# A change to a kernel

A Trainium2 kernel in raw Bass. Each change is traced through the code before it is run; then its result is given, and at the end why.

## The inputs

From the reference program:

~~~python
kernel_name = 'mk_decoder_postln_d2_seqx_r2_1117a1'
~~~

The reference program's inputs, by name, type and shape:

~~~text
x: float32 [8, 100, 512]
ctx_1024: float32 [8, 722, 512]
mask_BxS2_ik0: int32 [8, 722]
L0_attn_lmlg: float32 [512]
L0_attn_theta: float32 [512]
L0_attn_last_conv_init: float32 [512]
L0_xattn_Wq: float32 [512, 512]
L0_xattn_bq: float32 [512]
L0_xattn_Wk: float32 [512, 512]
L0_xattn_bk: float32 [512]
L0_xattn_Wv: float32 [512, 512]
L0_xattn_bv: float32 [512]
L0_xattn_Wo: float32 [512, 512]
L0_xattn_bo: float32 [512]
L0_ffn_U1: float32 [512, 128]
L0_ffn_V1: float32 [128, 2048]
L0_ffn_b1: float32 [2048]
L0_ffn_U2: float32 [2048, 128]
L0_ffn_V2: float32 [128, 512]
L0_ffn_b2: float32 [512]
L1_attn_Wq: float32 [512, 512]
L1_attn_Wk: float32 [512, 512]
L1_attn_Wv: float32 [512, 512]
L1_attn_Wo: float32 [512, 512]
L1_attn_gn_weight: float32 [512]
L1_attn_gn_bias: float32 [512]
L1_xattn_Wq: float32 [512, 512]
L1_xattn_Wkv: float32 [512, 1024]
L1_xattn_Wproj: float32 [512, 512]
L1_xattn_bproj: float32 [512]
L1_ffn_w1_w: float32 [2048, 512]
L1_ffn_w1_s: float32 [2048]
L1_ffn_w2_w: float32 [2048, 512]
L1_ffn_w2_s: float32 [2048]
L1_ffn_h1_w: float32 [2048, 2048]
L1_ffn_h1_s: float32 [2048]
L1_ffn_h2_w: float32 [2048, 2048]
L1_ffn_h2_s: float32 [2048]
L1_ffn_w3_w: float32 [512, 2048]
L1_ffn_w3_s: float32 [512]
~~~

## The kernel

This version passes the check below. Parts that the changes do not touch are left out, as marked.

~~~python
import concourse.bass as bass
from concourse import mybir
from contextlib import ExitStack
from collections import namedtuple
NB, T, D = 8, 100, 512
KEYS = 722
H, HD = 16, 32
P = 128
C = D // P
TOK = NB * T
HALF = TOK // 2
G = H // C
# ... lines 13 to 17 left out
KA = 512
# ... lines 19 to 25 left out
STACK = 3 * HD
# ... lines 27 to 50 left out
PAIRS = H // 2
# ... lines 52 to 60 left out
def decoder_kernel(nc, d):
    fp32, f32r, i32 = mybir.dt.float32, mybir.dt.float32r, mybir.dt.int32
    ACT, ALU, AX = mybir.ActivationFunctionType, mybir.AluOpType, mybir.AxisListType
    top = [-(-nc.sbuf_base // 64) * 64]
    LIMIT = nc.sbuf_usable_end
    def at(name, shape, dt):
        n = 4
        for x in shape[1:]:
            n *= x
        t = nc.alloc_sbuf_tensor_at(name, shape, dt, offset=top[0])
        top[0] += -(-n // 32) * 32
        assert top[0] <= LIMIT, (name, top[0], LIMIT)
        return t
# ... lines 74 to 76 left out
    with ctx:
# ... lines 78 to 90 left out
        mhalf = at("mhalf", [P, H], fp32)
# ... lines 92 to 94 left out
        resid = at("resid", [T, 2, D], fp32)
        rows = at("rows", [T, D], fp32)
        phase_at = top[0]
        wkv_at = top[0]
        wk, wv = pair("wk", [P, C, D]), pair("wv", [P, C, D])
        wqo_at = top[0]
        wqo = pair("wqo", [P, C, D])
        craw_at = top[0]
        ctx_raw = at("ctx_raw", [P, 2, KEYS], fp32)
# ... lines 104 to 109 stand in the diff
        conv_at = top[0]
        top[0] = kT_at
        ctx_more = at("ctx_more", [P, 2, KEYS], fp32)
        top[0] = conv_at
        kS = at("kS", [P, 2, G, KEYS], f32r)
# ... lines 115 to 121 stand in the diff
        mask_raw, maskb = at("mask_raw", [NB, KEYS], i32), at("maskb", [NB, KEYS], fp32)
        top[0] = raw_at + 4 * BLK
        rinv, lows = at("rinv", [P, C, T], fp32), at("lows", [P, C, T], fp32)
        top[0] = y_at + 4 * D
        oT_hi = at("oT_hi", [P, C, T], f32r)
        top[0] = resid_at + 4 * D
        oT = Pair(oT_hi, at("oT_lo", [P, C, T], f32r))
        top[0] = shared_end
# ... lines 130 to 133 left out
        top[0] = conv_at
# ... lines 135 to 139 left out
        top[0] = shared_end
        acc = at("acc", [P, C, TOK], fp32)
        top[0] = wkv_at
        v1, u2 = pair("v1", [P, FF]), pair("u2", [P, M, RANK])
        assert top[0] <= wqo_at
        top[0] = cT_at
# ... lines 146 to 148 left out
        top[0] = vv_at
        f_act, f_g = at("f_act", [P, 4, HALF], fp32), pair("f_g", [P, 4, HALF])
        assert top[0] <= kT_at
        top[0] = wkv_at
# ... lines 153 to 155 left out
        top[0] = wqo_at
# ... lines 157 to 161 left out
        top[0] = cT_at
# ... lines 163 to 166 left out
        top[0] = vv_at
# ... lines 168 to 173 left out
        top[0] = kT_at
        rk, rv = pair("rk", [P, C, D]), pair("rv", [P, C, D])
        cosx, sinx = at("cosx", [P, 2, HALF], fp32), at("sinx", [P, 2, HALF], fp32)
        top[0] = shared_end
# ... lines 178 to 182 left out
        k_dram = nc.dram_tensor("k_parts", (2, P, 2, KEYS), fp32, kind="Internal").ap()
        mask_dram = nc.dram_tensor("mask_bias", (NB, KEYS), fp32, kind="Internal").ap()
        def ps(name, n):
            return ctx.enter_context(nc.psum_tensor(name, [P, n], fp32))
        psS = [ps("psS0", 2 * KA), ps("psS1", 2 * KA)]
        psT = ps("psT", 2 * KA)
        psO = ps("psO", KA)
        psJ = ps("psJ", KA)
# ... lines 191 to 196 stand in the diff
        st_view = [t[:, :].rearrange("p (i n) -> p i n", i=2)[:, :, 0:HK * T] for t in st_bank]
        bank4b = [psT[:, 0:KA], psT[:, KA:2 * KA], psO[:, :], psJ[:, :]]
        consts_in, conv_in, x_in, small_ready = sem("consts_in"), sem("conv_in"), sem("x_in"), sem("small_ready")
# ... lines 200 to 202 left out
        ln_in, ln_y, ln_stat, ln_mv = sem("ln_in"), sem("ln_y"), sem("ln_stat"), sem("ln_mv")
        ln_eps, ln_rstd, ln_x = sem("ln_eps"), sem("ln_rstd"), sem("ln_x")
        tx_mm, tx_hi, tx_lo = sem("tx_mm"), sem("tx_hi"), sem("tx_lo")
        conv_done = sem("conv_done")
        out_done = sem("out_done")
# ... lines 208 to 216 stand in the diff
                         "v_lo s_mm decayed p_hi p_lo pv_mm g_sum g_mean g_dev g_sq g_sum2 g_eps g_root g_norm to_mm "
                         "o_affine o_hi o_lo")
        E = sems("ffn1_", "blk_used w_mm silu gated g_hi g_lo m_mm act conv_hi conv_lo")
        rows_in, apart = sem("rows_in"), sem("apart")
        def wait(eng, s, v):
            if isinstance(v, int) and v <= 0:
                return
            eng.wait_ge(s, v)
        def wait_apart(eng, s, v):
            wait(eng, s, v)
            if not isinstance(v, int):
                eng.sem_inc(apart, 1)
        def block_parts(name, i, w):
# ... lines 230 to 232 left out
            src = raw[:, n % 2, 0:wide]
            if len(w.hi.shape) == 2:
                sl = slice(wide * i, wide * (i + 1))
                return w.hi[:, sl], w.lo[:, sl], src
            k = wide // w.hi.shape[-1]
            sl = slice(k * i, k * (i + 1))
            return w.hi[:, sl, :], w.lo[:, sl, :], src.rearrange("p (a b) -> p a b", a=k)
# ... lines 240 to 245 stand in the diff
            nc.tensor.matmul(out, st[0], mv_[1], start=False, stop=False)
            return nc.tensor.matmul(out, st[1], mv_[0], start=False, stop=last)
        def col(name, c):
# ... lines 249 to 253 left out
        def _(sp):
            def blocks(name, k0, k):
                for i in range(k0, k0 + k):
# ... lines 257 to 267 stand in the diff
            def keys_out(L, b, g, i):
                k0, kn = HALVES[i]
# ... lines 270 to 288 stand in the diff
                    sp.wait_ge(A.q_lo, 2 * C * L + u + 1)
                    sp.dma_start(q_dram[:, :, m, h * HALF:(h + 1) * HALF].rearrange("x p t -> p x t"),
                                 qst[:, u % 2, :, :].bitcast(fp32)).then_inc((A.q_out0, A.q_out1)[h], 16)
            def queries_in(L, b, g):
                wait_apart(sp, A.st_mm, H * (b + NB * L) + G * (g + 1) - H)
                for r, x in enumerate((0, 0, 1)):
                    sp.dma_start(qS[HD * r:HD * (r + 1), G * g:G * (g + 1), :].bitcast(fp32),
                                 q_dram[x, :, g, bass.ds(b * T, T)].rearrange("(j p) t -> p j t", j=G))\
                      .then_inc((A.qs_in0, A.qs_in1, A.qs_in2, A.qs_in3)[g], 16)
# ... lines 298 to 333 stand in the diff
                with nc.sync.Fori(0, NB - 1) as b:
                    batch(b, False)
                batch(NB - 1, True)
            def row(n, k):
                sp.dma_start(rows[:, :], d[n][:, :].broadcast_to([T, D])).then_inc(rows_in, 16)
# ... lines 339 to 347 stand in the diff
            sp.dma_start(mask_raw[:, :], d["mask"]).then_inc(A.mask_in, 16)
            blocks("wv0", 0, 2)
            blocks("wq0", 0, 2)
            sp.wait_ge(A.mask_done, 1)
            sp.dma_start(mask_dram[:, :], maskb[:, :]).then_inc(A.mask_out, 16)
            keys_out(0, 0, 0, 0)
            keys_out(0, 0, 0, 1)
# ... lines 355 to 357 left out
            sp.wait_ge(A.o_scaled, NB)
            for n, k in (("u1", 1), ("v1", 2), ("u2", 2), ("v2", 1), ("rq", 2)):
                blocks(n, 0, k)
            sp.wait_ge(A.resid_done, NB)
# ... lines 362 to 365 left out
            sp.wait_ge(F.acc_mm, 2 * M)
            for t, n in ((ctab, "cos"), (stab, "sin"), (rotm, "rotm"), (decay, "decay")):
# ... lines 368 to 374 stand in the diff
            for n in ("wk1", "wv1", "wq1"):
                blocks(n, 0, 2)
            keys_out(1, 0, 0, 0)
            keys_out(1, 0, 0, 1)
# ... lines 379 to 381 left out
            sp.wait_ge(A.o_scaled, 2 * NB)
            with nc.sync.Fori(0, FFN_PAIRS) as i:
                for e in range(2):
                    sp.wait_ge(w_split, 2 * i + (BLOCKS["w12"] + e - 1))
                    sp.dma_start(raw[:, e, :], d["ffn"][bass.ds(2 * i + e, 1)].rearrange("a p n -> (a p) n"))\
                      .then_inc(raw_in[e], 16)
            for b in range(NB):
                sp.wait_ge(ln_x, LN_LAST + b + 1)
# ... lines 390 to 392 left out
        def _(pool):
            def split_lo(name, i, w):
                n = BLOCKS[name] + i
                hi, lo, src = block_parts(name, i, w)
                pool.wait_ge(w_hi, n + 1)
# ... lines 398 to 405 stand in the diff
                nc.gpsimd.tensor_tensor(pT[:, h % 4, :, T:2 * T], p[:, h % 2, :].rearrange("p (k t) -> p k t", k=NKC),
                                        pT[:, h % 4, :, 0:T], ALU.subtract).then_inc(A.pt_lo, 1)
            def low_values(L, b):
                B = b + NB * L
                wait_apart(pool, A.u_done, PAIRS * B + PAIRS)
                wait_apart(pool, A.pt_lo, H * B + H)
                for j in range(G):
                    r = HD * (1 + j % 2)
                    wait_apart(pool, A.x_done, G * B + j)
                    nc.gpsimd.tensor_copy(lows[HD * j:HD * (j + 1), :, :], heads_sum[r:r + HD, j:H:G, :])                      .then_inc(A.x_done, 1)
                wait_apart(pool, A.x_done, G * B + G)
            def pads(n):
                nc.gpsimd.memset(vv[:, :, :, 2 * HD:3 * HD].bitcast(fp32), 1.0).then_inc(A.pads, 1)
                pool.wait_ge(A.pads, n + 1)
                nc.gpsimd.memset(kS[STACK:TROWS, :, :, :].bitcast(fp32), 1.0).then_inc(A.pads, 1)
                nc.gpsimd.memset(qS[STACK:TROWS, :, :].bitcast(fp32), 1.0).then_inc(A.pads, 1)
                pool.wait_ge(A.pads, n + 3)
            def root(n, s):
                wait_apart(pool, ln_mv, n + 1)
                nc.gpsimd.tensor_scalar(veps[:, s, :], mv[:, s, 1:2], EPS, None, ALU.add).then_inc(ln_eps, 1)
                wait_apart(pool, ln_eps, n + 1)
                nc.gpsimd.tensor_tensor(rstd[:, s, :], veps[:, s, :], mhalf[0:T, 0:1], ALU.pow).then_inc(ln_rstd, 1)
            def add_bias(L, b, s, n, done):
                wait_apart(pool, ln_y, n - (0 if s is None else 1))
                s = s or 0
                nc.gpsimd.tensor_tensor(resid[:, s, :], x_res[:, b, :], rows[:, :], ALU.add).then_inc(done, 1)
            def attention(L, base):
                def batch(b, last, first=False):
# ... lines 434 to 442 stand in the diff
                    low_values(L, b)
                pool.wait_ge(rows_in, 16 + 32 * L)
                batch(0, False, first=True)
# ... lines 446 to 448 left out
                root(base + NB - 1, 0)
# ... lines 450 to 453 left out
            nc.gpsimd.memset(nmx[:, :, :], 1.0).then_inc(A.pads, 1)
# ... lines 455 to 458 left out
            pool.wait_ge(A.mask_in, 16)
            nc.gpsimd.tensor_scalar(maskb[:, :], mask_raw[:, :], 0.0, MASKED, ALU.is_equal, ALU.mult)\
              .then_inc(A.mask_done, 1)
# ... lines 462 to 471 left out
            nc.gpsimd.memset(kS[STACK:STACK + 1, :, :, :].bitcast(fp32), 0.0).then_inc(A.pads, 1)
# ... lines 473 to 487 left out
            def rope_sum(u):
# ... lines 489 to 491 left out
                nc.gpsimd.tensor_tensor(qk[u // (2 * C)][:, m, h * HALF:(h + 1) * HALF], cosx[:, u % 2, :],
                                        sinx[:, u % 2, :], ALU.add).then_inc(R.rope, 1)
# ... lines 494 to 538 left out
            pool.wait_ge(ln_in, LN_RET + NB)
# ... lines 540 to 555 left out
        def _(act):
            def transposed_hi(n, b):
                act.wait_ge(tx_mm, n + 1)
                nc.scalar.activation(xT.hi[:, :, b * T:(b + 1) * T],
                                     tx_bank[n % 4][:, 0:C * T].rearrange("p (c t) -> p c t", c=C), ACT.Copy)\
                  .then_inc(tx_hi, 1)
            def weights_hi(name, i, w):
                n = BLOCKS[name] + i
                hi, _, src = block_parts(name, i, w)
# ... lines 565 to 581 stand in the diff
                    act.wait_ge(A.q_mm, n + 1)
                    if u >= 2:
                        act.wait_ge((A.q_out0, A.q_out1)[u % 2], 16 * (n // 2))
                    dst, src = qst[:, u % 2, 0, :], bank4[u % 4][:, 0:HALF]
                    if L == 0:
                        nc.scalar.activation(dst, src, ACT.Identity, bias=col("bq", u // 2)).then_inc(A.q_hi, 1)
                    else:
                        nc.scalar.activation(dst, src, ACT.Copy).then_inc(A.q_hi, 1)
            def keys_hi(L, b, g, i):
                n = 8 * (b + NB * L) + 2 * g + i
                k0, kn = HALVES[i]
                act.wait_ge(A.k_mm, n + 1)
                wait(act, (A.kd_out0, A.kd_out1)[i], 16 * (C * (b + NB * L) + g))
                dst = kst[:, i, 0, 0:kn]
                if L == 0:
                    nc.scalar.activation(dst, psJ[:, 0:kn], ACT.Identity, bias=col("bk", g)).then_inc(A.k_hi, 1)
                else:
                    nc.scalar.activation(dst, psJ[:, 0:kn], ACT.Copy).then_inc(A.k_hi, 1)
            def values_hi(L, b, j):
                B = b + NB * L
                act.wait_ge(A.v_mm, NKC * B + j + 1)
                if j == 0:
                    wait(act, A.pv_mm, PAIRS * B)
                n = key_rows(j)
                nc.scalar.activation(values_at(vv, n, j, 0),
                                     v_bank[j][0:n, 0:D].rearrange("p (r e c) -> p r e c", e=2, c=HD), ACT.Copy)\
                  .then_inc(A.v_hi, 1)
            def attention(L):
                def probs(b, h):
                    B, e = b + NB * L, h % 2
                    act.wait_ge(A.st_mm, H * B + h + 1)
                    wait(act, A.pt_lo, H * B + h - 1)
                    nc.scalar.activation(p[:, e, :].rearrange("p (i n) -> p i n", i=2), st_view[e], ACT.Exp,
                                         scale=SCALE).then_inc(A.exped, 1)
                def probs_hi(b, h):
                    B, e = b + NB * L, h % 2
                    if e == 0:
                        wait(act, A.pv_mm, PAIRS * B + h // 2 - 1)
                    nc.scalar.activation(pT[:, h % 4, :, 0:T].rearrange("p (i k) t -> p i k t", i=2),
                                         st_view[e].rearrange("p i (k t) -> p i k t", k=HK), ACT.Exp, scale=SCALE)\
                      .then_inc(A.pt_hi, 1)
                def max_rows(b, t):
                    act.wait_ge(A.t_mm, PAIRS * (b + NB * L) + t + 1)
# ... lines 625 to 634 stand in the diff
                    cp.then_inc(A.z_done, 1)
                def batch(b, last):
                    for t in range(PAIRS):
# ... lines 638 to 651 left out
                        else:
                            if t < PAIRS - 1:
                                max_rows(b, t + 1)
                            probs(b, 2 * t + 1)
                            probs_hi(b, 2 * t + 1)
                    if not last:
# ... lines 658 to 664 stand in the diff
                        keys_hi(L, b + 1, 2, 0)
                    act.wait_ge(A.o_biased if L == 0 else A.o_scaled, b + 1 + (NB if L else 0))
                    nc.scalar.activation(oT.hi[:, :, :], oraw[:, :, :], ACT.Copy).then_inc(A.o_hi, 1)
# ... lines 668 to 695 left out
            for b in range(NB):
                act.wait_ge(ln_in, LN_CONV + b + 1)
                wait(act, ln_x, LN_CONV + b - 1)
                nc.scalar.activation(y[:, b % 2, :], ln_bank[b % 2][0:T, :], ACT.Copy).then_inc(ln_y, 1)
# ... lines 700 to 713 left out
            act.wait_ge(ln_in, LN_ATT0 + NB)
# ... lines 715 to 724 left out
            for u in range(2 * M):
                act.wait_ge(F.h_mm, u + 1)
                wait(act, F.h_lo, u - 3)
# ... lines 728 to 737 left out
            for u in range(R_UNITS):
                m, h = u // 2 % C, u % 2
                act.wait_ge(R.q_mm, u + 1)
                nc.scalar.activation(qk[u // (2 * C)][:, m, h * HALF:(h + 1) * HALF], bank4[u % 4][:, 0:HALF],
                                     ACT.Copy).then_inc(R.q_raw, 1)
            def operands_hi(b):
                ts = bass.ds(b * T, T)
                wait_apart(act, R.v_mm, b)
                nc.scalar.activation(xb.hi[:, :, :], xT.hi[:, :, ts], ACT.Copy)
                nc.scalar.activation(xb.lo[:, :, :], xT.lo[:, :, ts], ACT.Copy).then_inc(R.x_ready, 1)
# ... lines 748 to 752 left out
                nc.scalar.activation(kb.hi[:, :, :], qk[1][:, :, ts], ACT.Copy).then_inc(R.kb_hi, 1)
            def probs_hi(b, g):
                act.wait_ge(R.decayed, C * b + g + 1)
                wait(act, R.pv_mm, C * b + g - 1)
                nc.scalar.activation(pb.hi[:, g % 2, :], p_raw[:, g % 2, :], ACT.Copy).then_inc(R.p_hi, 1)
            def ffn_hi(i, e):
                act.wait_ge(raw_in[e], 16 * i + 16 * (BLOCKS["w12"] // 2 + 1))
                nc.scalar.activation(fw.hi[:, e, :], raw[:, e, :], ACT.Copy).then_inc(w_hi, 1)
            def retention_values_hi(b):
                act.wait_ge(R.v_mm, b + 1)
                wait(act, R.pv_mm, C * b)
                nc.scalar.activation(vb.hi[:, :], psT[0:T, 0:D], ACT.Copy).then_inc(R.v_hi, 1)
# ... lines 765 to 837 left out
            for stage, (name, steps, func) in enumerate((("h1s", M, ACT.Gelu), ("h2s", M, ACT.Gelu),
                                                         ("w3s", C, ACT.Copy))):
                if stage:
                    act.wait_ge(E.m_mm, 2 * M * stage)
                    act.wait_ge(E.act, 2 * M * stage)
                    for k in range(M):
                        nc.scalar.activation(hid.hi[:, k, :], h_act[:, k, :], ACT.Copy).then_inc(E.conv_hi, 1)
# ... lines 845 to 865 left out
        def _(dve):
# ... lines 867 to 871 left out
            def norm_stats(n, s, src):
                nc.vector.bn_stats(stats[:, s, :], src).then_inc(ln_stat, 1)
                wait_apart(dve, ln_stat, n + 1)
                nc.vector.bn_aggr(mv[:, s, :], stats[:, s, :]).then_inc(ln_mv, 1)
            def norm_apply(n, s, src, b):
                dve.wait_ge(ln_rstd, n + 1)
                nc.vector.tensor_scalar(x_res[:, b, :], src,
                                        mv[:, s, 0:1], rstd[:, s, :], ALU.subtract, ALU.mult).then_inc(ln_x, 1)
            def transposed_lo(n, b):
                dve.wait_ge(tx_hi, n + 1)
                sl = slice(b * T, (b + 1) * T)
                nc.vector.tensor_tensor(xT.lo[:, :, sl],
                                        tx_bank[n % 4][:, 0:C * T].rearrange("p (c t) -> p c t", c=C),
                                        xT.hi[:, :, sl], ALU.subtract).then_inc(tx_lo, 1)
            def keys_lo(L, b, g, i):
                kn = HALVES[i][1]
                dve.wait_ge(A.k_hi, 8 * (b + NB * L) + 2 * g + i + 1)
                hi, lo = kst[:, i, 0, 0:kn], kst[:, i, 1, 0:kn]
                if L == 0:
                    nc.vector.scalar_tensor_tensor(lo, psJ[:, 0:kn], col("bk", g), hi, ALU.add, ALU.subtract)\
                      .then_inc(A.k_lo, 1)
                else:
                    nc.vector.tensor_tensor(lo, psJ[:, 0:kn], hi, ALU.subtract).then_inc(A.k_lo, 1)
            def queries_lo(L):
                for u in range(2 * C):
                    dve.wait_ge(A.q_hi, 2 * C * L + u + 1)
                    hi, lo, src = qst[:, u % 2, 0, :], qst[:, u % 2, 1, :], bank4[u % 4][:, 0:HALF]
                    if L == 0:
                        nc.vector.scalar_tensor_tensor(lo, src, col("bq", u // 2), hi, ALU.add, ALU.subtract)\
                          .then_inc(A.q_lo, 1)
                    else:
                        nc.vector.tensor_tensor(lo, src, hi, ALU.subtract).then_inc(A.q_lo, 1)
            def values_lo(L, b, j):
                dve.wait_ge(A.v_hi, NKC * (b + NB * L) + j + 1)
                n = key_rows(j)
                nc.vector.tensor_tensor(values_at(vv, n, j, 1),
                                        v_bank[j][0:n, 0:D].rearrange("p (r e c) -> p r e c", e=2, c=HD),
# ... lines 909 to 916 stand in the diff
                    wait_apart(dve, A.s_mm, H * (b + NB * L) + h + 1)
                    nc.vector.tensor_reduce(nraw[:, h % 2:h % 2 + 1], psS[0][0:T, 0:KEYS], AX.X, ALU.max, negate=True)\
                      .then_inc(A.maxed, 1)
# ... lines 920 to 939 stand in the diff
                    dve.wait_ge(A.x_done, G * B + G)
                    nc.vector.tensor_tensor(oraw[:, :, :], oraw[:, :, :], lows[:, :, :], ALU.add).then_inc(A.o_sum, 1)
                    dve.wait_ge(A.o_sum, B + 1)
                    dve.wait_ge(A.r_done, B + 1)
                    nc.vector.tensor_tensor(oraw[:, :, :], oraw[:, :, :], rinv[:, :, :], ALU.mult).then_inc(A.o_scaled, 1)
                    if L == 0:
                        dve.wait_ge(A.o_scaled, B + 1)
# ... lines 947 to 952 stand in the diff
                        if t >= 2:
# ... lines 954 to 959 stand in the diff
                            keys_lo(L, b, *KEYS_AT[t])
                        if t in NEXT_KEYS_AT and not last:
# ... lines 962 to 968 stand in the diff
                    heads_out(b, PAIRS - 2)
                    heads_out(b, PAIRS - 1)
# ... lines 971 to 984 left out
                    dve.wait_ge(A.o_hi, B + 1)
                    nc.vector.tensor_tensor(oT.lo[:, :, :], oraw[:, :, :], oT.hi[:, :, :], ALU.subtract)\
                      .then_inc(A.o_lo, 1)
# ... lines 988 to 998 stand in the diff
                max_parts(0, 0)
                batch(0, False, first=True)
# ... lines 1001 to 1006 stand in the diff
            MAGIC = 1.5 * 2.0 ** 23
            def reduce_angle(x, n):
                chain(nc.vector.tensor_scalar(n, x, 1.0 / 6.283185307179586, MAGIC, ALU.mult, ALU.add))
                chain(nc.vector.tensor_scalar(n, n, -MAGIC, None, ALU.add))
                for part in TWO_PI:
                    chain(nc.vector.scalar_tensor_tensor(x, n, -part, x, ALU.mult, ALU.add))
# ... lines 1013 to 1016 left out
            chain(nc.vector.tensor_tensor(dec[:, :, :], kvec[:, :, :],
                                          e1[:, :].unsqueeze(2).to_broadcast([P, C, TAPS]), ALU.mult))
            assert link[0] == CH_DEC
            chain(nc.vector.tensor_tensor(ang[:, :, :], kvec[:, :, :],
                                          th[:, :].unsqueeze(2).to_broadcast([P, C, TAPS]), ALU.mult))
# ... lines 1022 to 1036 left out
            for k in range(1, NB):
                for c in range(C):
                    dve.wait_ge(conv_done, C * (k - 1) + c + 1)
                    nc.vector.scalar_tensor_tensor(acc[:, c, k * T:TOK], cin[:, c, 0:TOK - k * T], taps[:, c, k:k + 1],
                                                   acc[:, c, k * T:TOK], ALU.mult, ALU.add).then_inc(conv_done, 1)
# ... lines 1042 to 1051 left out
            for b in range(NB):
                dve.wait_ge(ln_y, LN_CONV + b + 1)
# ... lines 1054 to 1065 left out
            def norm(n, b, s, src, other):
                dve.wait_ge(ln_in, n + 1)
                dve.wait_ge(ln_x, n - 1 if s is not None else n)
                s = s or 0
                nc.vector.tensor_tensor(y[:, s, :], src, other, ALU.add).then_inc(ln_y, 1)
                dve.wait_ge(ln_y, n + 1)
# ... lines 1072 to 1089 left out
            for u in range(2 * M):
                dve.wait_ge(F.h_act, u + 1)
                wait(dve, F.acc_mm, u - 3)
# ... lines 1093 to 1104 left out
            for u in range(R_UNITS):
                dve.wait_ge(R.rot_mm, u + 1)
                wait(dve, R.rope, u - 1)
# ... lines 1108 to 1124 left out
            def retention_dve(b, cur=True, prev=True, before=True, after=True):
# ... lines 1126 to 1169 left out
                if cur:
                    dve.wait_ge(R.pv_mm, C * b + C)
                    nc.vector.tensor_reduce(gsum[:, :], heads(psO[0:T, 0:D]), AX.X, ALU.add).then_inc(R.g_sum, 1)
                    dve.wait_ge(R.g_sum, b + 1)
                    nc.vector.tensor_scalar(gneg[:, :], gsum[:, :], -1.0 / HD, None, ALU.mult).then_inc(R.g_mean, 1)
# ... lines 1175 to 1187 left out
            dve.wait_ge(ln_in, LN_RET + NB)
# ... lines 1189 to 1210 left out
            def gate_parts(i, q):
# ... lines 1212 to 1215 left out
                nc.vector.tensor_tensor(hid.lo[sl], gated[:, q % 2, :], hid.hi[sl], ALU.subtract).then_inc(E.g_lo, 1)
# ... lines 1217 to 1229 left out
        def _(pe):
            def keys(L, b, g, i, weights=None):
                B = b + NB * L
                k0, kn = HALVES[i]
                wait(pe, A.k_lo, 8 * B + 2 * g + i)
                if g == 0 and i == 0 and not weights:
                    pe.wait_ge(A.ctx_even, 2 * B + 2)
                    pe.wait_ge(A.ctx_odd, 2 * B + 2)
                for c in range(C):
                    if weights:
                        pe.wait_ge(w_split, BLOCKS[weights] + c // 2 + 1)
                        pe.wait_ge((A.ctx_even, A.ctx_odd)[c % 2], 2 * B + c // 2 + 1)
# ... lines 1242 to 1244 left out
                mm.then_inc(A.k_mm, 1)
            def values(L, b, j):
                B = b + NB * L
                if j < 2:
                    wait(pe, A.pt_hi, H * B - 1)
                elif j < 4:
                    wait(pe, A.pt_hi, H * B)
                else:
                    pe.wait_ge(A.v_lo, NKC * B + j - 3)
# ... lines 1254 to 1257 left out
                mm.then_inc(A.v_mm, 1)
            def transpose_x(n, b):
                pe.wait_ge(ln_x, n + 1)
                wait(pe, tx_lo, n - 3)
# ... lines 1262 to 1265 left out
            def queries(L, w):
                for u in range(2 * C):
                    m, h = u // 2, u % 2
                    wait(pe, A.q_lo, 2 * C * L + u - 3)
# ... lines 1270 to 1272 left out
                                   (xT.hi[:, c, tk], xT.lo[:, c, tk]), c == 0, c == C - 1)
                    mm.then_inc(A.q_mm, 1)
            def attention(L, base):
# ... lines 1276 to 1284 stand in the diff
                        if k0 and h % 2 == 0:
                            wait(pe, A.rows_set, PAIRS * B + h // 2)
                        mm = nc.tensor.matmul(psS[0][0:T, k0:k0 + kn], qS[0:SROWS, h, :],
                                              kS[0:SROWS, g % 2, j, k0:k0 + kn], start=True, stop=True)
                    mm.then_inc(A.s_mm, 1)
                def max_turned(b, t):
                    pe.wait_ge(A.nm, PAIRS * (b + NB * L) + t + 1)
                    for e in range(2):
                        mm = nc.tensor.transpose(psS[0][0:3, KEYS + e * T:KEYS + (e + 1) * T], nmx[:, e, :],
                                                 ident[0:T, 0:T])
                    mm.then_inc(A.t_mm, 1)
                def scores_turned(b, h):
                    B = b + NB * L
                    g, j = divmod(h, G)
                    if h % 2 == 0:
                        pe.wait_ge(A.rows_set, PAIRS * B + h // 2 + 1)
                    if h < 2:
                        pe.wait_ge(A.v_lo, NKC * (B + 1))
                    wait(pe, A.pt_hi, H * B + h - 1)
# ... lines 1304 to 1308 left out
                    mm.then_inc(A.st_mm, 1)
                def weighted(b, h):
                    B, t, e = b + NB * L, h // 2, h % 2
                    pe.wait_ge(A.pt_lo, H * B + h + 1)
                    if e == 0:
                        wait(pe, A.u_done, PAIRS * B + t)
                    if h == 0:
                        wait(pe, ln_y, base + b)
# ... lines 1317 to 1322 left out
                def batch(b, last):
# ... lines 1324 to 1360 left out
                    pe.wait_ge(A.o_lo, b + 1 + (NB if L else 0))
                    pe.wait_ge(A.u_done, PAIRS * (b + NB * L) + PAIRS)
# ... lines 1363 to 1365 left out
                    mm.then_inc(ln_in, 1)
# ... lines 1367 to 1382 left out
            for b in range(NB):
                if b == 0:
                    pe.wait_ge(conv_done, C * (NB + 1))
                wait(pe, ln_y, LN_CONV + b - 1)
# ... lines 1387 to 1647 left out
~~~

## The check

Each version is built for the chip and then run in the instruction-level simulator with its race detector on. The run must end, and the outputs must be finite and agree with the reference within bounds. A version can fail by a data race, a semaphore race, a deadlock, NaN or inf, wrong values, a read of memory that it has not written, or a refusal by the build. The simulator fills memory that was never written with NaN and refuses most reads of bytes that still belong to an earlier tile.

## Change 1, to the kernel above

~~~diff
--- before.py
+++ after.py
@@ -104,6 +104,9 @@
         cT_at = top[0]
         cT = pair("cT", [P, C, KEYS])
         vv_at = top[0]
+        top[0] = cT_at + 4 * C * KEYS
+        ctx_late = at("ctx_late", [P, C, KEYS], fp32)
+        top[0] = vv_at
         vv = at("vv", [P, NKC, H // 2, VB], f32r)
         kT_at = top[0]
         kst = at("kst", [P, 2, 2, KH], f32r)
@@ -115,7 +118,7 @@
         qS = at("qS", [P, H, T], f32r)
         u_at = top[0]
         heads_sum = at("heads_sum", [STACK, H, T], fp32)
-        nraw, nmx = at("nraw", [T, 2], fp32), at("nmx", [T, 2, 3], fp32)
+        nmx = at("nmx", [T, 2, 3], fp32)
         top[0] = u_at
         qst = at("qst", [P, 2, 2, HALF], f32r)
         top[0] = u_at
@@ -191,6 +194,7 @@
         ln_bank = [psO[:, :], psJ[:, :]]
         bank4 = [t[:, i:i + KA] for i in (0, KA) for t in psS]
         tx_bank = bank4
+        nraw = psS[0][0:T, KEYS + 2 * T:KEYS + 2 * T + 2]
         st_bank = [psS[1], psT]
         v_bank = [psS[1][:, 0:KA], psS[1][:, KA:2 * KA], psT[:, 0:KA], psT[:, KA:2 * KA], psS[1][:, 0:KA],
                   psS[1][:, KA:2 * KA]]
@@ -208,9 +212,9 @@
         ffn0_resid = sem("ffn0_resid")
         def sems(prefix, names):
             return namedtuple("Sems", names)(*[sem(prefix + n) for n in names.split()])
-        A = sems("att_", "ctx_in0 ctx_in1 more_in ctx_hi ctx_even ctx_odd k_mm k_hi k_lo kd_out0 kd_out1 ks_in0 ks_in1 v_mm v_hi v_lo "
+        A = sems("att_", "ctx_in0 ctx_in1 more_in ctx_hi ctx_even ctx_odd k_mm k_hi k_lo kd_out0 kd_out1 ks_in0 ks_in1 ks_in2 ks_in3 v_mm v_hi v_lo "
                          "q_mm q_hi q_lo q_out0 q_out1 qs_in0 qs_in1 qs_in2 qs_in3 s_mm maxed nm_hi nm t_mm rows_set st_mm exped pt_hi pt_lo pv_mm "
-                         "u_done r_done z_done x_done o_sum o_scaled o_biased o_hi o_lo resid_done mask_in mask_done "
+                         "u_done sums r_done z_done x_done o_sum o_scaled o_biased o_hi o_lo resid_done mask_in mask_done "
                          "mask_out pads")
         F = sems("ffn0_", "p_mm p_hi p_lo h_mm h_act h_hi h_lo acc_mm q_hi q_lo")
         R = sems("ret_", "tables_in q_mm q_raw rot_mm cos sin rope zero kb_hi k_ready x_ready q_hi q_ready v_mm v_hi "
@@ -240,6 +244,10 @@
         def values_at(t, n, j, part):
             v = t[0:n, j].rearrange("p r (x c) -> p r x c", x=5)
             return v[:, :, part:part + 4:3, :]
+        def context_part(b, c):
+            if c < 2:
+                return ctx_raw[:, c, :]
+            return ctx_more[:, c - 2, :] if isinstance(b, int) and b == 0 else ctx_late[:, c, :]
         FFN0_W = {"u1": u1, "v1": v1, "u2": u2, "v2": v2}
         def three(out, st, mv_, first, last, n=None):
             nc.tensor.matmul(out, st[0], mv_[0], start=first, stop=False)
@@ -257,11 +265,16 @@
                     n = BLOCKS[name] + i
                     wait(sp, w_split, n - 1)
                     sp.dma_start(raw[:, n % 2, :], d[name][i]).then_inc(raw_in[n % 2], 16)
-            def context(L, b, cs):
-                for c in cs:
-                    wait_apart(sp, (A.ctx_even, A.ctx_odd)[c % 2], 2 * (NB * L + b) + c // 2)
-                    sp.dma_start(ctx_raw[:, c % 2, :], d["ctxT"][c, :, bass.ds(b * KEYS, KEYS)])\
-                      .then_inc((A.ctx_in0, A.ctx_in1)[c % 2], 16)
+            def context(L, b):
+                for c in range(2):
+                    wait_apart(sp, (A.ctx_even, A.ctx_odd)[c], 2 * (NB * L + b))
+                    sp.dma_start(ctx_raw[:, c, :], d["ctxT"][c, :, bass.ds(b * KEYS, KEYS)])\
+                      .then_inc((A.ctx_in0, A.ctx_in1)[c], 16)
+            def context_rest(L, b):
+                wait_apart(sp, A.k_mm, 2 * C * (NB * L + b))
+                for c in range(2, C):
+                    sp.dma_start(ctx_late[:, c, :], d["ctxT"][c, :, bass.ds(b * KEYS, KEYS)])\
+                      .then_inc(A.more_in, 16)
             def context_more():
                 for c in range(2, C):
                     sp.dma_start(ctx_more[:, c % 2, :], d["ctxT"][c, :, 0:KEYS]).then_inc(A.more_in, 16)
@@ -270,19 +283,20 @@
                 wait_apart(sp, A.k_lo, 8 * (NB * L + b) + (2 * g + i + 1))
                 sp.dma_start(k_dram[g % 2, :, :, k0:k0 + kn], kst[:, i, :, 0:kn].bitcast(fp32))\
                   .then_inc((A.kd_out0, A.kd_out1)[i], 16)
-            def keys_in(L, b, g):
-                B = b + NB * L
+            def keys_in(L, b, t):
+                B, g, j = b + NB * L, t // 2, 2 * (t % 2)
                 wait_apart(sp, A.kd_out0, 16 * C * B + 16 * (g + 1))
                 wait_apart(sp, A.kd_out1, 16 * C * B + 16 * (g + 1))
-                wait_apart(sp, A.st_mm, H * B + G * (g - 1))
+                wait_apart(sp, A.st_mm, H * B + 2 * t - 6)
+                ks_in = (A.ks_in0, A.ks_in1, A.ks_in2, A.ks_in3)[t % 4]
                 for r, x in enumerate((0, 1, 0)):
-                    sp.dma_start(kS[HD * r:HD * (r + 1), g % 2, :, :].bitcast(fp32),
-                                 k_dram[g % 2, :, x, :].rearrange("(j p) n -> p j n", j=G))\
-                      .then_inc((A.ks_in0, A.ks_in1)[g % 2], 16)
+                    sp.dma_start(kS[HD * r:HD * (r + 1), g % 2, j:j + 2, :].bitcast(fp32),
+                                 k_dram[g % 2, HD * j:HD * (j + 2), x, :].rearrange("(j p) n -> p j n", j=2))\
+                      .then_inc(ks_in, 16)
                 if L == 1:
-                    sp.dma_start(kS[STACK:STACK + 1, g % 2, :, :].bitcast(fp32),
-                                 mask_dram[bass.ds(b, 1), :].unsqueeze(1).to_broadcast([1, G, KEYS]))\
-                      .then_inc((A.ks_in0, A.ks_in1)[g % 2], 16)
+                    sp.dma_start(kS[STACK:STACK + 1, g % 2, j:j + 2, :].bitcast(fp32),
+                                 mask_dram[bass.ds(b, 1), :].unsqueeze(1).to_broadcast([1, 2, KEYS]))\
+                      .then_inc(ks_in, 16)
             def queries_out(L):
                 for u in range(2 * C):
                     m, h = u // 2, u % 2
@@ -298,36 +312,43 @@
             def attention_loads(L):
                 def batch(b, last):
                     if not last:
-                        context(L, b + 1, (0, 1))
+                        context(L, b + 1)
                     keys_out(L, b, 2, 1)
-                    keys_in(L, b, 2)
+                    keys_in(L, b, 4)
+                    keys_out(L, b, 3, 0)
+                    keys_in(L, b, 5)
                     if not last:
                         queries_in(L, b + 1, 0)
-                    keys_out(L, b, 3, 0)
                     keys_out(L, b, 3, 1)
                     if not last:
-                        context(L, b + 1, (2, 3))
-                    keys_in(L, b, 3)
+                        context_rest(L, b + 1)
+                    keys_in(L, b, 6)
+                    keys_in(L, b, 7)
                     if not last:
                         queries_in(L, b + 1, 1)
                         queries_in(L, b + 1, 2)
                         keys_out(L, b + 1, 0, 0)
                         keys_out(L, b + 1, 0, 1)
                         keys_in(L, b + 1, 0)
+                        keys_in(L, b + 1, 1)
                         keys_out(L, b + 1, 1, 0)
                         queries_in(L, b + 1, 3)
                         keys_out(L, b + 1, 1, 1)
-                        keys_in(L, b + 1, 1)
+                        keys_in(L, b + 1, 2)
+                        keys_in(L, b + 1, 3)
                         keys_out(L, b + 1, 2, 0)
                 def first():
                     keys_in(L, 0, 0)
+                    keys_in(L, 0, 1)
                     keys_out(L, 0, 1, 0)
                     keys_out(L, 0, 1, 1)
-                    keys_in(L, 0, 1)
                     queries_out(L)
                     sp.wait_ge(A.q_out0, 16 * C * (L + 1))
                     sp.wait_ge(A.q_out1, 16 * C * (L + 1))
-                    for g in range(C):
+                    queries_in(L, 0, 0)
+                    keys_in(L, 0, 2)
+                    keys_in(L, 0, 3)
+                    for g in range(1, C):
                         queries_in(L, 0, g)
                     keys_out(L, 0, 2, 0)
                 first()
@@ -339,9 +360,8 @@
             sp.dma_start(cols[:, :], d["cols"]).then_inc(conv_in, 16)
             sp.dma_start(kvec[:, :, :], d["kvec"]).then_inc(conv_in, 16)
             blocks("wk0", 0, 2)
-            context(0, 0, (0,))
+            context(0, 0)
             sp.dma_start(cin[:, :, :], d["xT"]).then_inc(x_in, 16)
-            context(0, 0, (1,))
             context_more()
             sp.dma_start(ident[:, :], d["ident"]).then_inc(consts_in, 16)
             row("bo", 0)
@@ -368,7 +388,7 @@
                 sp.dma_start(t[:], d[n]).then_inc(R.tables_in, 16)
             blocks("ro", 0, 2)
             sp.wait_ge(R.rope, R_UNITS)
-            context(1, 0, (0, 1))
+            context(1, 0)
             context_more()
             sp.wait_ge(ffn0_resid, NB)
             row("bproj", 2)
@@ -398,8 +418,7 @@
                 nc.gpsimd.tensor_tensor(lo, src, hi, ALU.subtract).then_inc(w_split, 1)
             def context_lo(L, b, c):
                 wait_apart(pool, A.ctx_hi, 4 * (b + NB * L) + c + 1)
-                src = ctx_more if isinstance(b, int) and b == 0 and c >= 2 else ctx_raw
-                nc.gpsimd.tensor_tensor(cT.lo[:, c, :], src[:, c % 2, :], cT.hi[:, c, :], ALU.subtract)\
+                nc.gpsimd.tensor_tensor(cT.lo[:, c, :], context_part(b, c), cT.hi[:, c, :], ALU.subtract)\
                   .then_inc((A.ctx_even, A.ctx_odd)[c % 2], 1)
             def probs_lo(L, b, h):
                 wait_apart(pool, A.pt_hi, H * (b + NB * L) + h + 1)
@@ -434,9 +453,9 @@
                     for t in range(PAIRS):
                         probs_lo(L, b, 2 * t)
                         probs_lo(L, b, 2 * t + 1)
-                        if t == 0 and not first:
+                        if t == 1 and not first:
                             root(base + b - 1, 0)
-                        if t == 1:
+                        if t == 2:
                             add_bias(L, b, None, base + b, A.resid_done)
                         if t in CONTEXT_AT and not last:
                             context_lo(L, b + 1, CONTEXT_AT[t][0])
@@ -565,17 +584,11 @@
                 act.wait_ge(raw_in[n % 2], 16 * (n // 2 + 1))
                 nc.scalar.activation(hi, src, ACT.Copy).then_inc(w_hi, 1)
             def context_hi(L, b, c):
-                src = ctx_raw
-                if not isinstance(b, int) or b:
-                    act.wait_ge((A.ctx_in0, A.ctx_in1)[c % 2], 16 * (2 * b + c // 2 + (2 * NB - 1) * L))
-                elif c < 2:
-                    act.wait_ge((A.ctx_in0, A.ctx_in1)[c], 16 + 16 * (2 * NB - 1) * L)
-                else:
-                    act.wait_ge(A.more_in, 32 + 32 * L)
-                    src = ctx_more
+                B = b + NB * L
+                act.wait_ge((A.ctx_in0, A.ctx_in1, A.more_in, A.more_in)[c], (16, 16, 32, 32)[c] * (B + 1))
                 if c == 0:
-                    wait(act, A.k_mm, 2 * C * (b + NB * L))
-                nc.scalar.activation(cT.hi[:, c, :], src[:, c % 2, :], ACT.Copy).then_inc(A.ctx_hi, 1)
+                    wait(act, A.k_mm, 2 * C * B)
+                nc.scalar.activation(cT.hi[:, c, :], context_part(b, c), ACT.Copy).then_inc(A.ctx_hi, 1)
             def queries_hi(L):
                 for u in range(2 * C):
                     n = 2 * C * L + u
@@ -625,10 +638,14 @@
                     nc.scalar.activation(qS[STACK:TROWS, 2 * t:2 * t + 2, :],
                                          psS[0][0:3, KEYS:KEYS + 2 * T].rearrange("p (e t) -> p e t", e=2), ACT.Copy)\
                       .then_inc(A.rows_set, 1)
-                def high_values(b):
+                def sums_and_high_values(b):
                     B = b + NB * L
                     act.wait_ge(A.u_done, PAIRS * B + PAIRS)
                     wait(act, A.o_lo, B)
+                    for j in range(G):
+                        r = 2 * HD * (1 - j % 2)
+                        cp = nc.scalar.activation(rinv[HD * j:HD * (j + 1), :, :], heads_sum[r:r + HD, j:H:G, :], ACT.Copy)
+                    cp.then_inc(A.sums, 1)
                     for j in range(G):
                         r = HD * (j % 2)
                         cp = nc.scalar.activation(oraw[HD * j:HD * (j + 1), :, :], heads_sum[r:r + HD, j:H:G, :], ACT.Copy)
@@ -658,7 +675,7 @@
                         values_hi(L, b + 1, 0)
                         values_hi(L, b + 1, 1)
                         keys_hi(L, b + 1, 1, 1)
-                    high_values(b)
+                    sums_and_high_values(b)
                     if not last:
                         values_hi(L, b + 1, 2)
                         values_hi(L, b + 1, 3)
@@ -909,8 +926,7 @@
                                         values_at(vv, n, j, 0), ALU.subtract).then_inc(A.v_lo, 1)
             def context_lo(L, b, c):
                 dve.wait_ge(A.ctx_hi, 4 * (b + NB * L) + c + 1)
-                src = ctx_more if isinstance(b, int) and b == 0 and c >= 2 else ctx_raw
-                nc.vector.tensor_tensor(cT.lo[:, c, :], src[:, c % 2, :], cT.hi[:, c, :], ALU.subtract)\
+                nc.vector.tensor_tensor(cT.lo[:, c, :], context_part(b, c), cT.hi[:, c, :], ALU.subtract)\
                   .then_inc((A.ctx_even, A.ctx_odd)[c % 2], 1)
             def attention(L, base):
                 def head_max(b, h):
@@ -920,20 +936,17 @@
                 def max_parts(b, t):
                     B = b + NB * L
                     dve.wait_ge(A.maxed, H * B + 2 * t + 2)
-                    nc.vector.tensor_copy(nmx[:, :, 1].bitcast(f32r), nraw[:, :]).then_inc(A.nm_hi, 1)
+                    nc.vector.tensor_copy(nmx[:, :, 1].bitcast(f32r), nraw).then_inc(A.nm_hi, 1)
                     dve.wait_ge(A.nm_hi, PAIRS * B + t + 1)
-                    nc.vector.tensor_tensor(nmx[:, :, 2], nraw[:, :], nmx[:, :, 1], ALU.subtract).then_inc(A.nm, 1)
+                    nc.vector.tensor_tensor(nmx[:, :, 2], nraw, nmx[:, :, 1], ALU.subtract).then_inc(A.nm, 1)
                 def heads_out(b, t):
                     dve.wait_ge(A.pv_mm, PAIRS * (b + NB * L) + t + 1)
                     nc.vector.tensor_reduce(heads_sum[:, 2 * t:2 * t + 2, :],
                                             psO[0:STACK, 0:4 * T].rearrange("p (e x t) -> p e t x", e=2, x=2), AX.X,
                                             ALU.add).then_inc(A.u_done, 1)
                 def inverse_sums(b):
-                    dve.wait_ge(A.u_done, PAIRS * (b + NB * L) + PAIRS)
-                    for j in range(G):
-                        r = 2 * HD * (1 - j % 2)
-                        rc = nc.vector.reciprocal(rinv[HD * j:HD * (j + 1), :, :], heads_sum[r:r + HD, j:H:G, :])
-                    rc.then_inc(A.r_done, 1)
+                    dve.wait_ge(A.sums, b + NB * L + 1)
+                    nc.vector.reciprocal(rinv[:, :, :], rinv[:, :, :]).then_inc(A.r_done, 1)
                 def outputs(b):
                     B = b + NB * L
                     dve.wait_ge(A.z_done, B + 1)
@@ -947,6 +960,12 @@
                         nc.vector.tensor_tensor(oraw[:, :, :], oraw[:, :, :],
                                                 cols4("bv", C).unsqueeze(2).to_broadcast([P, C, T]), ALU.add)\
                           .then_inc(A.o_biased, 1)
+                def add_residual(b):
+                    dve.wait_ge(A.resid_done, b + NB * L + 1)
+                    dve.wait_ge(ln_in, base + b + 1)
+                    dve.wait_ge(ln_x, base + b)
+                    nc.vector.tensor_tensor(y[:, 0, :], psO[0:T, 0:D], resid[:, 0, :], ALU.add).then_inc(ln_y, 1)
+                    dve.wait_ge(ln_y, base + b + 1)
                 def batch(b, last, first=False):
                     B = b + NB * L
                     for t in range(PAIRS):
@@ -954,6 +973,8 @@
                             heads_out(b, t - 2)
                         if t < PAIRS - 1:
                             head_max(b, 2 * t + 2)
+                            if t == 0 and not first:
+                                add_residual(b - 1)
                             head_max(b, 2 * t + 3)
                             max_parts(b, t + 1)
                         if t in KEYS_AT:
@@ -962,7 +983,7 @@
                             keys_lo(L, b + 1, *NEXT_KEYS_AT[t])
                         if t == 0 and not first:
                             norm_stats(base + b - 1, 0, y[:, 0, :])
-                        if t == 2 and not first:
+                        if t == 3 and not first:
                             norm_apply(base + b - 1, 0, y[:, 0, :], b - 1)
                         if t in CONTEXT_AT and not last:
                             context_lo(L, b + 1, CONTEXT_AT[t][1])
@@ -988,11 +1009,6 @@
                     if not last:
                         values_lo(L, b + 1, 4)
                         values_lo(L, b + 1, 5)
-                    dve.wait_ge(A.resid_done, B + 1)
-                    dve.wait_ge(ln_in, base + b + 1)
-                    dve.wait_ge(ln_x, base + b)
-                    nc.vector.tensor_tensor(y[:, 0, :], psO[0:T, 0:D], resid[:, 0, :], ALU.add).then_inc(ln_y, 1)
-                    dve.wait_ge(ln_y, base + b + 1)
                 head_max(0, 0)
                 keys_lo(L, 0, 2, 0)
                 head_max(0, 1)
@@ -1001,6 +1017,7 @@
                 with nc.vector.Fori(1, NB - 1) as b:
                     batch(b, False)
                 batch(NB - 1, True)
+                add_residual(NB - 1)
                 norm_stats(base + NB - 1, 0, y[:, 0, :])
                 norm_apply(base + NB - 1, 0, y[:, 0, :], NB - 1)
             TWO_PI = (6.28125, 1.9350051879882812e-03, 3.0199159819567e-07)
@@ -1276,9 +1293,10 @@
                 def scores(b, h):
                     B = b + NB * L
                     g, j = divmod(h, G)
+                    if j % 2 == 0:
+                        n = 48 * (2 * b + g // 2 + 1) if L == 0 else 64 * (2 * b + g // 2 + 1) + 48 * 2 * NB
+                        pe.wait_ge((A.ks_in0, A.ks_in1, A.ks_in2, A.ks_in3)[h // 2 % 4], n)
                     if j == 0:
-                        n = 48 * (2 * b + g // 2 + 1) if L == 0 else 64 * (2 * b + g // 2 + 1) + 48 * 2 * NB
-                        pe.wait_ge((A.ks_in0, A.ks_in1)[g % 2], n)
                         pe.wait_ge((A.qs_in0, A.qs_in1, A.qs_in2, A.qs_in3)[g], 48 * (B + 1))
                     wait(pe, A.maxed, H * B + h)
                     for k0, kn in PIECES:
~~~

### Trace

1. Hunks, in order.
 - `ctx_late` [P,C,KEYS] is placed at `cT_at + 4 * C * KEYS`; `top[0]` is restored.
 - `nraw` leaves SBUF for `psS[0]` columns 922..923, and `nmx` moves down.
 - Semaphores `ks_in2`, `ks_in3` and `sums` are added.
 - `context_part`, `context` and `context_rest` change the sources and counts of `ctx_in0`, `ctx_in1` and `more_in`.
 - `keys_in` moves pairs t=0..7 instead of groups g, and the SP order changes to match.
 - Pool runs `root` at t=1 and `add_bias` at t=2.
 - ACT copies the sums into `rinv`, and DVE takes the reciprocal in place.
 - `add_residual` moves into t=0 of the next batch, and `norm_apply` to t=3.
 - PE waits on `ks_in` once per pair.

2. `ctx_late`. One part of `cT` is 4·4·722 = 11552 bytes, a multiple of 32. If `pair` allocates hi then lo (its body is left out), `ctx_late` is exactly `cT.lo`. `vv_at` is unchanged, so nothing grows. Only c=2,3 are loaded, and `context_lo` then subtracts in place at identical addresses; `tensor_tensor` has no 2-port mode, so no second half is written early. Can the DMA overwrite a low part still in use? `context_rest` waits for `k_mm` = 8B, after the previous batch's last key matmul. That batch's values are issued at the end of the batch before it, and the Trainium skill (TensorE) states that matmuls complete in program order. This closes under the hi-then-lo layout.

3. Context counts. `ctx_in0` and `ctx_in1` get 16 per batch, and `more_in` gets 2·16. The waits are 16(B+1) and 32(B+1). At L=1, b=0 the total is 8·32+32 = 288 = 32·9. The next `context_rest` is gated by `k_mm`, after the ACT wait. `context_part` picks `ctx_more` only for the integer b=0, which is what `context_more` fills. Closed.

4. `nraw` in PSUM. Columns 922..923 lie in bank 1 of `psS0`; the scores end at 722, the turned maxima at 922, and `bank4[2]` uses only 512..911. A `start=True` clears bits, not data. `max_parts` has one PSUM tensor input, and the fp32 write is legal. Could PE write bank 1 while DVE reads `nraw`? After heads 2t+2 and 2t+3, `scores` of 2t+4 may write bank 0, but `if k0 and h % 2 == 0` makes its second piece wait for `rows_set` t+2. That follows `t_mm`, which follows `A.nm`, after both reads. The odd head waits for the even head's `maxed`. The transposes wait for `nm`. Closed. `nmx` at `u_at`+6400 begins where `heads_sum` and `qst` end.

5. `keys_in` slots. Pair t reuses the slot of t−4, whose heads end at `st_mm` = H·B+2t−6: t=4 gives 2, t=5 gives 4, and t=0 of the next batch gives H·B−6, after heads 8 and 9 of the old batch. Each semaphore gets two loads a batch, and `2 * b + g // 2 + 1` counts them: 48 each, or 64 at L=1 after 768. The refill of a semaphore waits for `st_mm`, after the old PE wait. Closed for `kS` and for the counts.

6. The other side of `keys_in` is its DRAM source. Group 0 is read from `k_dram[0]` by t=0 (rows 0..63) and t=1 (rows 64..127). Group 2 is written back to `k_dram[0]`, all 128 rows, by `keys_out(L, 0, 2, 0)`. What holds that write behind the t=1 read? `keys_out` waits only for `k_lo`, here 5.
 - The fifth `k_lo` is `keys_lo(L, 0, 2, 0)`, which DVE issues between `head_max(0, 0)` and `head_max(0, 1)`.
 - `head_max(0, 0)` needs `s_mm` = 1, so PE has passed `ks_in0` ≥ 48, which is t=0 only.
 - `ks_in1` is first waited at h=2.
 - `scores(0, 2)` waits for `maxed` = 2, that is `head_max(0, 1)`, after `keys_lo(2, 0)`. So the key matmul precedes the `ks_in1` wait in any PE order that does not deadlock, although the PE batch is left out.

 Before the change all four heads were read under `ks_in0`, so the same chain covered the whole of `k_dram[0]`.

7. Another path for that order? SP waits for `q_out0` and `q_out1` after issuing t=1, but those are other DMAs. The SP `keys_in(L, 0, 2)` and `keys_in(L, 0, 3)` wait for `kd_out` of group 1, not for `ks_in1`. Both DMAs sit on the SP queue; the Trainium skill (DMA) says a later descriptor's completion shows earlier reads finished on that one engine's queue, but nothing orders DMAs across the 16 engines, and the ordering an author has is the completion semaphore. The t=1 read has 32 rows on its outer destination dimension and the write has 128, so a row need not stay on one engine. No printed wait joins them. The t=1 load is issued long before, so the data would likely be right; the order is what is missing.

8. Whether other groups share this gap depends on `KEYS_AT` and `NEXT_KEYS_AT`, which are left out. The finding needs only the first batch.

9. SP waits for deadlock. `keys_out(3,0)` now comes before `keys_in(5)`, whose `st_mm` threshold is 4. `context_rest` follows `keys_out(3,1)`, whose `k_lo` = 8B+8 already implies its `k_mm`. Thresholds 6 and 8 precede `queries_in` of group 1 at 8. Nothing printed closes a cycle.

10. `rinv`. ACT waits for `o_lo` = B, after the previous product by `rinv`, then copies 32 partitions from 64 or 0 to 32j. DVE waits for `sums` before the in-place reciprocal, and `outputs` waits for `r_done`. The place of `inverse_sums` is left out. The data order closes.

11. `add_residual(b-1)` follows `head_max(b,2)`. PE's `weighted(b,0)` waits for `ln_y` = base+b, so `psO` is read first. A cycle needs `weighted(b,0)` before `scores(b,2)`; that PE order is left out, while DVE's `heads_out(b, t-2)` at t=2 fits a later place. Pool's `add_bias` also waits for `ln_y` = base+b before rewriting `resid`. `root` at t=1 follows `norm_stats` at t=0, and `norm_apply` at t=3 waits for `ln_rstd`. No fault follows.

12. Weighing. The PSUM move, the overlay, the slots and the counts close. The unordered pair is the t=1 read of `k_dram[0]` rows 64..127 against `keys_out(0,2,0)`, met in the first attention batch before any value can differ. The forecast is a data race in DRAM. The main doubt is whether the detector takes two DMAs of one queue as ordered.

Verdict before the run: it fails with a data race (chance of passing: 36 in 100).

### Result

The version passed the check.

## Why change 1 passed

A near version was refused by the build:

~~~text
AssertionError: SBUF tensor ctx_late_72 offset=150416 not aligned to 32
  line 1663, in kernel: decoder_kernel(nc, d)
  line 108, in decoder_kernel: ctx_late = at("ctx_late", [P, 2, KEYS], fp32)
  line 70, in at: t = nc.alloc_sbuf_tensor_at(name, shape, dt, offset=top[0])
~~~

From that version to this one:

~~~diff
--- before.py
+++ after.py
@@ -105,6 +105,6 @@
         cT = pair("cT", [P, C, KEYS])
         vv_at = top[0]
-        top[0] = cT_at + 4 * (C + 2) * KEYS
-        ctx_late = at("ctx_late", [P, 2, KEYS], fp32)
+        top[0] = cT_at + 4 * C * KEYS
+        ctx_late = at("ctx_late", [P, C, KEYS], fp32)
         top[0] = vv_at
         vv = at("vv", [P, NKC, H // 2, VB], f32r)
@@ -248,5 +248,5 @@
             if c < 2:
                 return ctx_raw[:, c, :]
-            return ctx_more[:, c - 2, :] if isinstance(b, int) and b == 0 else ctx_late[:, c - 2, :]
+            return ctx_more[:, c - 2, :] if isinstance(b, int) and b == 0 else ctx_late[:, c, :]
         FFN0_W = {"u1": u1, "v1": v1, "u2": u2, "v2": v2}
         def three(out, st, mv_, first, last, n=None):
@@ -274,5 +274,5 @@
                 wait_apart(sp, A.k_mm, 2 * C * (NB * L + b))
                 for c in range(2, C):
-                    sp.dma_start(ctx_late[:, c - 2, :], d["ctxT"][c, :, bass.ds(b * KEYS, KEYS)])\
+                    sp.dma_start(ctx_late[:, c, :], d["ctxT"][c, :, bass.ds(b * KEYS, KEYS)])\
                       .then_inc(A.more_in, 16)
             def context_more():
~~~

The riskiest reuse is `k_dram`: pair t=1 reads `k_dram[0]` under `ks_in1`, and group 2 is later written back over the same rows. On SP, `keys_in(L, 0, 2)` stands between them and runs `wait_apart(sp, A.kd_out0, 16 * C * B + 16 * (g + 1))`, which at B=0 is 32. The second 16 comes from `keys_out(L, 0, 1, 0)`, issued after the t=1 load. That store has 128 partitions on both sides, so k=16. The Trainium skill (DMA) states that each engine's semaphore write lands only after every earlier write from that engine. At 32 the t=1 read is therefore over. The same holds in later batches. Order within a ring is enough here too: a later packet's write, the increment included, comes after an earlier packet's read, and the count of 32 covers all 16 engines.

The near version shows the overlay's constraint, a build rule taken from the message: offsets must be multiples of 32. `4 * (C + 2) * KEYS` is 17328, which leaves 16, as does 150416. `4 * C * KEYS` is 11552 = 361·32. Rows 2 and 3 of the larger tensor start 5776 bytes further, at the same bytes as before, and `ctx_late[:, c, :]` keeps to those rows.

On a chip. No chip run of this version is shown, and a pass in the simulator leaves that open.

The trace in hindsight. Step 7 went wrong. It set `q_out0` and `q_out1` aside as "other DMAs" and `kd_out` as not `ks_in1`, and concluded "No printed wait joins them". It assumed that only `ks_in1` could show the t=1 load finished. It took the skill page's warning about order across engines without its statement that the completion increment is strongly ordered behind all earlier writes of each engine. The printed SP order, t=1 load, then `keys_out(L, 0, 1, 0)`, then the `kd_out0` wait in `keys_in(L, 0, 2)`, with 128 partitions per store, gives that order on all 16 engines. The `q_out0` and `q_out1` waits in `first()` give it again. Step 12 therefore ranked a fault that the passing version does not have.

Step 8 said later groups depend on `KEYS_AT`; the printed SP order settles them by the same waits. Step 2 noted 11552 as a multiple of 32, which is right and is the point that the near version failed.

To carry over. When a DRAM buffer's load is split across semaphores, look for a wait on a later 16-engine DMA of the same issuing queue before calling the next store unordered. For an overlaid tensor, check its byte offset modulo 32.
